# A change to a kernel

A Trainium2 kernel in raw Bass. Each change is traced through the code before it is run; then its result is given, and at the end why.

## The inputs

The reference program's inputs, by name, type and shape:

~~~text
x: float32 [4, 512, 128]
ctx_1024: float32 [4, 77, 128]
itok_BxS_0_1023: int32 [4, 512]
itok_BxS2_0_2047: int32 [4, 77]
mask_Bx1xSxS2_if1: int32 [4, 1, 512, 77]
L0_xattn_W_out: float32 [128, 128]
L0_xattn_b_out: float32 [128]
L0_ffn_W1: float32 [8, 128, 512]
L0_ffn_b1: float32 [8, 512]
L0_ffn_W2: float32 [8, 512, 128]
L0_ffn_b2: float32 [8, 128]
L0_ffn_Wr: float32 [128, 8]
L0_ffn_br: float32 [8]
L1_xattn_W_q: float32 [128, 128]
L1_xattn_b_q: float32 [128]
L1_xattn_W_k: float32 [128, 128]
L1_xattn_b_k: float32 [128]
L1_xattn_W_v: float32 [128, 128]
L1_xattn_b_v: float32 [128]
L1_ffn_router_w: float32 [128, 8]
L1_ffn_router_b: float32 [8]
L1_ffn_sw1: float32 [128, 256]
L1_ffn_sb1: float32 [256]
L1_ffn_sw2: float32 [256, 128]
L1_ffn_sb2: float32 [128]
L1_ffn_rw1: float32 [8, 128, 256]
L1_ffn_rb1: float32 [8, 256]
L1_ffn_rw2: float32 [8, 256, 128]
L1_ffn_rb2: float32 [8, 128]
L2_xattn_q1_w: float32 [128, 128]
L2_xattn_q2_w: float32 [128, 128]
L2_xattn_kv1_w: float32 [256, 128]
L2_xattn_kv2_w: float32 [256, 128]
L2_xattn_proj_w: float32 [128, 128]
L2_xattn_proj_b: float32 [128]
L2_xattn_norm_w: float32 [128]
L2_xattn_lambda_1: float32 [1, 16, 1, 1]
L2_xattn_lambda_2: float32 [1, 16, 1, 1]
L2_ffn_Wg: float32 [128, 8]
L2_ffn_bg: float32 [8]
L2_ffn_W1: float32 [8, 128, 512]
L2_ffn_b1: float32 [8, 512]
L2_ffn_W2: float32 [8, 512, 128]
L2_ffn_b2: float32 [8, 128]
L3_xattn_Wqkv: float32 [384, 128]
L3_xattn_Wout: float32 [128, 128]
L3_xattn_b_out: float32 [128]
L3_xattn_Wgate: float32 [128, 128]
L3_xattn_b_gate: float32 [128]
L3_xattn_gamma: float32 [128]
L3_xattn_beta: float32 [128]
L3_ffn_rms_weight: float32 [128]
L3_ffn_gate_w: float32 [8, 128]
L3_ffn_w1: float32 [8, 448, 128]
L3_ffn_w2: float32 [8, 128, 448]
L3_ffn_w3: float32 [8, 448, 128]
~~~

## The kernel

This version passes the check below. Parts that the changes do not touch are left out, as marked.

~~~python
from contextlib import ExitStack
import numpy as np
import concourse.bass as bass
from concourse import mybir
F32 = mybir.dt.float32
F32R = mybir.dt.float32r
I32 = mybir.dt.int32
U32 = mybir.dt.uint32
ALU = mybir.AluOpType
ACT = mybir.ActivationFunctionType
AX = mybir.AxisListType
P = 128
B, S, K, D = 4, 512, 77, 128
NT = B * S // P
TG = S // P
NG = NT // TG
H, HD = 16, D // 16
# ... lines 18 to 34 left out
TILES = 2 * B * S // SLOTS + E - 1
ROW = D + 1
# ... lines 37 to 61 left out
FFNS = {
# ... lines 63 to 67 left out
PACK = {"L2f": 4 * P + 4 * D + 4 + D, "L3f": 2 * 4 * 112 + 4 * D}
def build(nc, x_in, par_in, mask_in, w_in, out, sorted_x, sorted_y):
    ctx = ExitStack()
    def sb(name, shape, dt=F32):
        return ctx.enter_context(nc.sbuf_tensor(name, shape, dt))
    def under(name, widths, skip=()):
        with ExitStack() as freed:
            tensors = []
            for i, n in enumerate(widths):
                if i < len(skip) and skip[i]:
                    freed.enter_context(nc.sbuf_tensor(f"{name}_skip{i}", [P, skip[i]], F32))
                tensors.append(freed.enter_context(nc.sbuf_tensor(f"{name}{i}", [P, n], F32R)))
            return tensors
    def plain_sem(name):
        return ctx.enter_context(nc.semaphore(name))
    roles = {}
    class Signal:
        def __init__(self, role, total):
            sm, base = roles.get(role) or (ctx.enter_context(nc.semaphore(role)), 0)
            self.sem, self.base, self.total = sm, base, total
            roles[role] = (sm, base + total)
        def at(self, n):
            return self.base + n
    def sem(name, total=1):
        return Signal(name, total)
    with ctx:
        X = sb("X", [P, NT, D])
        q2_low = under("q2_low", [NT * P])[0]
        xn = sb("xn", [P, NT, D])
        x_low = under("x_low", [NT * P])[0]
        xnT = sb("xnT", [P, NT * P])
        x_up = under("x_up", [NT * P])[0]
        qa = sb("qa", [P, NT * P])
        q2_up = under("q2_up", [NT * P])[0]
# ... lines 102 to 107 left out
        regA = sb("regA", [P, 8192])
        kb_0 = under("kb_0", [4 * H * K], skip=[4096])[0]
        kb_2 = under("kb_2", [8 * H * K])[0]
        w_halves = under("w_halves", [4 * 512], skip=[4096 + 4 * H * K])[0]
        halves_3 = under("halves_3", [8 * 4 * 112], skip=[(2 * NT + 16) * ROW + 8 * D])[0]
        halves_2 = under("halves_2", [4 * 512], skip=[4 * PACK["L2f"]])[0]
# ... lines 114 to 120 stand in the diff
        k1T = sb("k1T", [P, B * K])
        k2T = sb("k2T", [P, B * K])
# ... lines 123 to 132 left out
        lam = sb("lam", [P, H])
# ... lines 134 to 173 left out
        PS = ctx.enter_context(nc.psum_tensor("PS", [P, 8, 512], F32))
        def pc(name, rows=P):
            at, n = COLUMN[name]
            return par[0:rows, at:at + n]
# ... lines 178 to 185 left out
        v_step = plain_sem("vector_step")
# ... lines 187 to 192 left out
            def one(self):
                self.n += 1
                return 1
# ... lines 196 to 241 left out
        def kv_stage(tag):
# ... lines 243 to 257 left out
            def bank(i):
                return i - 1 if tag == "L0x" else 6 + i % 2
# ... lines 260 to 316 left out
            def vector_keys(v, st):
                for i, w in enumerate(keysW):
# ... lines 319 to 323 left out
                    elif tag == "L2x":
                        nc.vector.tensor_copy((k1T, k2T)[i][:, :], src).then_inc(kv_read.sem, 1)
                    else:
                        nc.vector.tensor_tensor((k2T, k3T)[i][:, 0:B * K].rearrange("p (b k) -> p b k", b=B),
# ... lines 328 to 333 stand in the diff
            def vector_values(v, st):
                if tag == "L0x":
# ... lines 336 to 382 left out
                    v.wait_ge(kv_first["upper"].sem, kv_first["upper"].at(g + 1))
                    nc.vector.tensor_tensor(x_low[:, cols], xnT[:, cols], x_up[:, cols].bitcast(F32), ALU.subtract)\
                        .then_inc(kv_first["q_ready"].sem, 1)
                vector_blocks(v, st, (0, 1, 2))
            keys_ready = {"L0x": (kv_read, 1), "L1x": (kv_read, 1), "L2x": (kv_read, 2)}.get(tag)
            return dict(parts=parts, pool=pool_ctx if tag == "L3x" else None, tensor_start=tensor_start,
                        vector_start=vector_start, keysT=keysT, kT_ready=keys_ready or (kT_ready, 1),
                        all_read=(kv_read, total))
        def norm_stage(tag, x_ready, twice=False, post=None, before=None):
# ... lines 392 to 394 left out
            xT_psum = sem("xT_psum", NG)
# ... lines 396 to 401 left out
            def vector_functions(v, st):
                def statistics(g):
                    c = slice(TG * g, TG * g + TG)
                    for t in range(TG * g, TG * g + TG):
                        x_ready(v, t)
                        nc.vector.bn_stats(stats[:, t, :], X[:, t, :]).then_inc(v_step, st.one())
                    v.wait_ge(v_step, st.n)
                    for t in range(TG * g, TG * g + TG):
                        nc.vector.bn_aggr(mv[:, t, :], stats[:, t, :]).then_inc(v_step, st.one())
                    v.wait_ge(v_step, st.n)
                    if twice:
                        nc.vector.tensor_scalar(vare[:, 1, c], mv[:, c, 1], 1.0 + LN_EPS, LN_EPS * LN_EPS, ALU.mult, ALU.add)\
                            .then_inc(v_step, st.one())
                    nc.vector.tensor_scalar(vare[:, 0, c], mv[:, c, 1], LN_EPS, None, ALU.add).then_inc(v_step, st.one())
                    v.wait_ge(v_step, st.n)
                    v.sem_inc(var_ready.sem, 1)
                def apply(g):
                    v.wait_ge(rstd_ready.sem, rstd_ready.at(g + 1))
                    for t in range(TG * g, TG * g + TG):
                        dst = qa[:, t * D:t * D + D] if twice else xn[:, t, :]
                        r = rstd[:, 1 if twice else 0, t:t + 1]
                        nc.vector.tensor_scalar(dst, X[:, t, :], mv[:, t, 0:1], r, ALU.subtract, ALU.mult).then_inc(xn_ready.sem, 1)
                return statistics, apply
            def vector_tile(v, st, t):
                statistics, apply = vector_functions(v, st)
                if t % TG == TG - 1 and t < NT - 1:
# ... lines 428 to 437 stand in the diff
                    statistics(g)
                if g:
                    apply(g - 1)
            def vector(v, st):
                statistics, apply = vector_functions(v, st)
                if taken == NG:
                    return
                for g in range(taken, NG + 1):
                    if g < NG:
                        statistics(g)
                    if g > taken:
                        apply(g - 1)
            def pool_group(p, g):
# ... lines 451 to 465 left out
            def transpose_group(pe, g):
                pe.wait_ge(xn_ready.sem, xn_ready.at(TG * (g + 1)))
                if g >= 2:
                    read = upper_ready or xT_ready
                    pe.wait_ge(read.sem, read.at(g - 1))
# ... lines 471 to 474 left out
                last.then_inc(xT_psum.sem, 1)
            def tensor(pe, route=None):
                for g in range(NG - 1 if before == "ffn" else 0, NG):
                    transpose_group(pe, g)
                    if route and g:
# ... lines 480 to 500 stand in the diff
            q_used = sem("q_rotated" if tag == "L3x" else "q_copied", n * NG)
# ... lines 502 to 539 stand in the diff
                    a.wait_ge(q_sum.sem, q_sum.at(g + 1))
                    nc.scalar.activation(x_up[:, c], qb[:, c], ACT.Copy).then_inc(q_up.sem, 1)
            def vector(v, st):
                def lower(g):
                    c = slice(g * 512, g * 512 + 512)
                    v.wait_ge(q_up.sem, q_up.at(g + 1))
                    nc.vector.tensor_tensor(x_low[:, c], qb[:, c], x_up[:, c].bitcast(F32), ALU.subtract)\
                        .then_inc(q_ready.sem, 1)
                for g in range(NG):
                    c = slice(g * 512, g * 512 + 512)
                    v.wait_ge(q_psum.sem, q_psum.at(2 * g + 1))
                    nc.vector.tensor_tensor(qa[:, c], PS[:, 4, :], pc("cos"), ALU.mult).then_inc(q_used.sem, 1)
                    v.wait_ge(q_psum.sem, q_psum.at(2 * g + 2))
                    nc.vector.tensor_tensor(qb[:, c], PS[:, 5, :], pc("sin"), ALU.mult).then_inc(q_used.sem, 1)
                    v.wait_ge(q_used.sem, q_used.at(2 * g + 2))
                    nc.vector.tensor_tensor(qb[:, c], qa[:, c], qb[:, c], ALU.add).then_inc(q_sum.sem, 1)
                    if g:
# ... lines 557 to 562 stand in the diff
            units = NT * sets
            q = [(x_up, x_low), (q2_up, q2_low)]
            scale = {"L0x": float(D) ** -0.5, "L2x": float(HD) ** -0.5, "L3x": 1.0}[tag]
            key_halves = halves_of[tag][:, 0:2 * sets * B * K].rearrange("p (s u n) -> p s u n", s=sets, u=2)
            kb_ready = sem("kb_ready", 2 * sets * B)
            scores_ready = sem("scores", units)
            scores_used = sem("scores_used", units)
            to_shift = sem("to_shift", 0 if sets == 2 else units)
            shifted = sem("shifted_2" if sets == 2 else "shifted", units)
# ... lines 572 to 580 left out
            x_done = sem("x_done", NT)
# ... lines 582 to 621 left out
            def after_unit(u):
                d = u - (sets - 1) - lag
                return d // sets if d >= 0 and d % sets == 0 else None
            def tensor(pe):
# ... lines 626 to 633 stand in the diff
                    for r in range(RG):
                        keys_up, keys_low = (kb[:, s, b % 2, i, HR * r:HR * r + HR, :] for i in range(2))
# ... lines 636 to 669 left out
                    nc.tensor.transpose(PS[:, 7, 0:P], (oc2 if tag == "L2x" else oc)[:, t % 2, :], ident)\
# ... lines 671 to 714 left out
            def vector(v, st):
# ... lines 716 to 775 left out
                def finish(t):
# ... lines 777 to 789 left out
                    nc.vector.tensor_tensor(gdiff[:, t % 2, :], att, xn[:, t, :], ALU.subtract).then_inc(v_step, st.one())
# ... lines 791 to 794 left out
                def gate_out(t):
# ... lines 796 to 798 left out
                    v.wait_ge(v_step, st.n)
# ... lines 800 to 810 stand in the diff
                    done = after_unit(u) if u < units + lag else None
                    if tag == "L3x" and u >= 2:
# ... lines 813 to 827 left out
                        after_nm["vector_tile"](v, st, final)
# ... lines 829 to 832 left out
            def scalar(a, st):
# ... lines 834 to 839 left out
                for u in range(units + lag + (tag == "L3x")):
# ... lines 841 to 845 left out
                    if u < units:
                        for i, blocks in enumerate(groups):
# ... lines 848 to 857 left out
                            if full < width:
                                rows = BLOCKS[-1][2]
                                nc.scalar.activation(hT[0:rows, u % 2, i, full:width], PS[0:rows, bank, full:width],
                                                     ACT.Copy).then_inc(pT_ready.sem, 1)
                    if u + 1 < units:
                        exps(u + 1)
            def spread_keys(p, b, s, i):
                if b >= 2:
                    p.wait_ge(scores_ready.sem, scores_ready.at(sets * TG * (b - 1)))
                keysT = key_halves[:, s, i, b * K:b * K + K].unsqueeze(1).to_broadcast([P, H, K])
# ... lines 868 to 874 stand in the diff
                    src, (up, low) = kv["keysT"][s], (key_halves[:, s, i, :] for i in range(2))
                    if tag == "L3x":
                        nc.gpsimd.tensor_scalar(low, src, float(HD) ** -0.5, None, ALU.mult).then_inc(p_step, st.one())
                        p.wait_ge(p_step, st.n)
                        src = low
                    nc.gpsimd.tensor_scalar(up.bitcast(F32R), src, 1.0, None, ALU.mult).then_inc(p_step, st.one())
# ... lines 881 to 889 stand in the diff
                    nc.gpsimd.tensor_tensor(score[:, u % 3, :, :], score[:, u % 3, :, :],
                                            mx[:, u % 3, :].unsqueeze(2).to_broadcast([P, H, K]), ALU.subtract)\
                        .then_inc(shifted.sem, 1)
                for t in range(NT):
# ... lines 894 to 909 left out
                    if tag == "L2x":
# ... lines 911 to 914 left out
                        nc.gpsimd.tensor_tensor(osr[:, t % 2:t % 2 + 1], oss[:, t % 2:t % 2 + 1], mhalf[:, 0:1],
# ... lines 916 to 922 stand in the diff
            exp_ready = sem("exp", B)
# ... lines 924 to 926 left out
            x_done = sem("x_done", NT)
            def tensor(pe):
                def scores(b):
                    pe.wait_ge(q_ready.sem, q_ready.at(b + 1))
# ... lines 931 to 937 left out
                read, n_read = kv["all_read"]
                pe.wait_ge(read.sem, read.at(n_read))
                scores(0)
# ... lines 941 to 946 stand in the diff
                    last.then_inc(pT_psum.sem, 1)
                    pe.wait_ge(pT_ready.sem, pT_ready.at(b + 1))
                    if b >= 2:
                        pe.wait_ge(x_done.sem, x_done.at(TG * (b - 1)))
# ... lines 951 to 954 left out
            def vector(v, st):
                def shift(b):
                    v.wait_ge(scores_ready.sem, scores_ready.at(b + 1))
                    ps = PS[:, b % 2, 0:TG * K].rearrange("p (j k) -> p j k", j=TG)
                    m = mx[:, b % 2, 0:TG]
                    nc.vector.tensor_reduce(m, ps, AX.X, ALU.max).then_inc(v_step, st.one())
                    v.wait_ge(v_step, st.n)
                    nc.vector.tensor_tensor(score[:, b % 2, 0:TG, :], ps, m.unsqueeze(2).to_broadcast([P, TG, K]),
                                            ALU.subtract).then_inc(shifted.sem, 1)
                shift(0)
                for b in range(B):
                    if b + 1 < B:
                        shift(b + 1)
                    v.wait_ge(exp_ready.sem, exp_ready.at(b + 1))
                    r = rec[:, b % 2, 0:TG]
                    nc.vector.tensor_reduce(r, score[:, b % 2, 0:TG, :], AX.X, ALU.add).then_inc(v_step, st.one())
                    v.wait_ge(v_step, st.n)
                    nc.vector.reciprocal(r, r).then_inc(v_step, st.one())
                    v.wait_ge(v_step, st.n)
                    v.wait_ge(o_psum.sem, o_psum.at(b + 1))
                    for j in range(TG):
                        t = TG * b + j
                        nc.vector.scalar_tensor_tensor(X[:, t, :], PS[:, 4 + b % 2, j * P:j * P + P], r[:, j:j + 1],
                                                       X[:, t, :], ALU.mult, ALU.add).then_inc(x_done.sem, 1)
                        after_nm["vector_tile"](v, st, t)
            def scalar(a, st):
                def exps(b):
                    a.wait_ge(shifted.sem, shifted.at(b + 1))
                    nc.scalar.activation(score[:, b % 2, 0:TG, :], score[:, b % 2, 0:TG, :], ACT.Exp,
                                         scale=float(D) ** -0.5).then_inc(exp_ready.sem, 1)
                exps(0)
                for b in range(B):
                    a.wait_ge(pT_psum.sem, pT_psum.at(b + 1))
                    nc.scalar.activation(hT[0:K, b % 2, 0, :], PS[0:K, 2 + b % 2, :], ACT.Copy).then_inc(pT_ready.sem, 1)
                    if b + 1 < B:
                        exps(b + 1)
# ... lines 991 to 1019 left out
                        nc.tensor.matmul(PS[:, 7, i * P:i * P + P], pc("before"), oh, start=True, stop=True)
# ... lines 1021 to 1041 left out
            def scalar(a, st):
                a.wait_ge(e_in.sem, e_in.at(1))
                nc.scalar.activation(rt[:, 1, :, :], rt[:, 1, :, :], ACT.Exp).then_inc(e_out.sem, 1)
# ... lines 1045 to 1182 left out
        def sparse_route(tag, x_ready):
# ... lines 1184 to 1232 left out
                nc.tensor.matmul(place, pc("before"), onehots[:, :, t0:t1, :], start=True, stop=False)
# ... lines 1234 to 1238 left out
                    nc.tensor.matmul(within, pc("before"), onehots[:, :, t0:t1, :], start=True, stop=False)
# ... lines 1240 to 1247 left out
            def statistics(v, st, g):
                c = slice(TG * g, TG * g + TG)
                for t in range(TG * g, TG * g + TG):
                    x_ready(v, t)
                    nc.vector.bn_stats(stats[:, t, :], X[:, t, :]).then_inc(v_step, st.one())
                v.wait_ge(v_step, st.n)
                for t in range(TG * g, TG * g + TG):
                    nc.vector.bn_aggr(mv[:, t, :], stats[:, t, :]).then_inc(v_step, st.one())
                v.wait_ge(v_step, st.n)
                if tag == "L3f":
                    nc.vector.tensor_scalar(vare[:, 1, c], mv[:, c, 1], 1.0 + RMS_EPS, LN_EPS * RMS_EPS, ALU.mult, ALU.add)\
                        .then_inc(v_step, st.one())
                nc.vector.tensor_scalar(vare[:, 0, c], mv[:, c, 1], LN_EPS, None, ALU.add).then_inc(v_step, st.one())
                v.wait_ge(v_step, st.n)
                v.sem_inc(var_ready.sem, 1)
            def apply(v, st, g):
                v.wait_ge(rstd_ready.sem, rstd_ready.at(g + 1))
                for t in range(TG * g, TG * g + TG):
                    nc.vector.tensor_scalar(rows[:, 0, t, 0:D], X[:, t, :], mv[:, t, 0:1], rstd[:, 1 if tag == "L3f" else 0, t:t + 1],
                                            ALU.subtract, ALU.mult).then_inc(rows_ready.sem, 1)
# ... lines 1268 to 1340 left out
                    nc.vector.tensor_copy(ids, pc("row_ids").rearrange("p (a t) -> p a t", a=2)).then_inc(ids_ready.sem, 1)
# ... lines 1342 to 1460 left out
            return dict(logits_group=logits_group, ranks_unit=ranks_unit, rows_read=rows_read, logits_read=logits_read,
                        ranks_read=ranks_read, tensor_rows=tensor_rows, tensor_logits=tensor_logits, tensor_ranks=tensor_ranks,
# ... lines 1463 to 1469 stand in the diff
                if f:
# ... lines 1471 to 1475 left out
            halves = (halves_3 if gated else halves_2)[:, :].rearrange("p (b m u h) -> p b m u h", b=2, m=mats, u=2)
            x_slots, y_slots, pack_slots, y_back = tile_rows[tag], tile_out[tag], packs[tag], returned[tag]
            y_bank, x_bank = (6, 7) if gated else (4, 3)
            per_pack = [len(range(i, TILES, 4)) for i in range(4)]
# ... lines 1480 to 1482 left out
            y_scattered = [sem(f"y_scattered{i}", 32 * per_pack[i]) for i in range(4)]
            y_back_loaded = [sem(f"y_back_loaded{g}", 32) for g in range(NG)]
# ... lines 1485 to 1492 left out
            h_ready = sem("tile_h_gated" if gated else "tile_h", TILES * chunks)
# ... lines 1494 to 1496 left out
            x_done = sem("moe_x_done", NT)
# ... lines 1498 to 1501 left out
                return pack_slots[0:rows, i % 4, mats * hid:mats * hid + chunks * D].rearrange("p (c d) -> p c d", c=chunks)
# ... lines 1503 to 1508 stand in the diff
                    if i >= 4:
                        sp.wait_ge(y_ready.sem, y_ready.at(i - 3))
                    sp.dma_start(pack_slots[:, i % 4, :], w_in[tag][0][:, bass.ds(experts[i], 1), :].rearrange("p o c -> p (o c)"))\
                        .then_inc(pack_loaded[i % 4].sem, 16)
                def load_rows(i):
                    if i >= 8:
                        sp.wait_ge(y_scattered[i % 4].sem, y_scattered[i % 4].at(32 * (i // 4 - 1)))
# ... lines 1516 to 1539 left out
                    if i + 2 < TILES:
                        load_rows(i + 2)
# ... lines 1542 to 1551 stand in the diff
                    if i:
                        pe.wait_ge(xT_low.sem, xT_low.at(i))
                    for j in range(2):
                        last = nc.tensor.transpose(PS[:, x_bank, j * P:j * P + P], x_slots[:, i % 8, j, 0:D], ident)
                    last.then_inc(xT_psum.sem, 1)
# ... lines 1557 to 1595 left out
            def scalar(a, st):
# ... lines 1597 to 1628 left out
                for i in range(TILES):
# ... lines 1630 to 1635 left out
                    if gated:
                        a.wait_ge(y_psum.sem, y_psum.at(i + 1))
                        if i >= 4:
# ... lines 1639 to 1644 stand in the diff
                    for t in range(TG * g, TG * g + TG):
                        nc.scalar.activation(y_back[:, 1, t, :], y_back[:, 1, t, :], ACT.Copy, scale=gate[:, 1, t:t + 1])\
# ... lines 1647 to 1709 left out
            def pool(p, st):
                def lower_weights(i):
                    if gated:
                        p.wait_ge(w_up_ready.sem, w_up_ready.at(i + 1))
                        nc.gpsimd.tensor_tensor(halves[:, i % 2, 0, 1, :], firsts(i)[0], halves[:, i % 2, 0, 0, :].bitcast(F32),
                                                ALU.subtract).then_inc(w_low[0].sem, 1)
                lower_weights(0)
                lower_weights(1)
                for i in range(TILES):
# ... lines 1719 to 1721 left out
                    for j in range(2):
                        at = x_slots[:, i % 8, j, D:D + 1].bitcast(U32)
                        nc.gpsimd.indirect_dma_start(sorted_y, bass.IndirectOffsetOnAxis(ap=at, axis=0), y_slots[:, i % 4, j, :], None,
# ... lines 1725 to 1730 stand in the diff
        def ffn_stage(tag, nm, ro, kv=None, after_nm=None):
            kv_parts = kv["parts"] if kv else {}
# ... lines 1733 to 1736 left out
            upper_ready, logits_read, x_first = nm["upper_ready"], ro["logits"], ro["x_first"]
            c = FFNS[tag]
            n_e, chunks, rows, gated = c["experts"], c["chunks"], c["rows"], c["gated"]
            w1, w3, w2 = views(tag)
            steps = n_e * NG
            h_psum = sem("h_psum", steps * chunks)
            h_ready = sem("h_gated" if gated else "h", steps * chunks)
# ... lines 1744 to 1747 left out
            y_used = sem("y_used", TG * steps)
            if gated:
                s_ready = sem("silu", steps * chunks)
            def tensor(pe):
# ... lines 1752 to 1786 left out
                pe.wait_ge(upper_ready.sem, upper_ready.at(NG))
                hidden(0)
                ro["tensor_counts"](pe)
                for n in range(steps):
                    if n + 1 < steps:
                        hidden(n + 1)
                    output(n)
# ... lines 1794 to 1801 stand in the diff
                ro["scalar"](a, st)
                for i in range(steps * chunks):
                    n, k = i // chunks, i % chunks
                    if n == 3 and k == 0:
                        ro["scalar_b2"](a, st)
                    if k == 0:
                        kv_part("scalar", n, a, st)
                    a.wait_ge(h_psum.sem, h_psum.at(i + 1))
                    if gated:
                        if i >= 2:
                            a.wait_ge(h_ready.sem, h_ready.at(i - 1))
                        nc.scalar.activation(gact[0:rows, i % 2, :], PS[0:rows, i % 2, :], c["act"]).then_inc(s_ready.sem, 1)
                    else:
                        if k == 0 and n >= 2:
                            a.wait_ge(y_psum.sem, y_psum.at(n - 1))
                        col = (n // NG) * chunks + k
                        nc.scalar.activation(hT[:, n % 2, k, :], PS[:, i % 4, :], c["act"],
                                             bias=pc(f"{tag}_b1")[:, col:col + 1]).then_inc(h_ready.sem, 1)
            def vector(v, st):
# ... lines 1821 to 1839 left out
                for n in range(steps):
# ... lines 1841 to 1848 left out
                    for j in range(TG):
                        t = TG * g + j
                        if n >= NG:
                            v.wait_ge(y_used.sem, y_used.at(TG * (n - NG) + j + 1))
                        nc.vector.scalar_tensor_tensor(X[:, t, :], PS[:, 4 + n % 2, j * P:j * P + P],
                                                       wts[:, t, e:e + 1], X[:, t, :], ALU.mult, ALU.add)\
# ... lines 1855 to 1861 stand in the diff
                    p.wait_ge(h_psum.sem, h_psum.at(chunks * NG * (e - 1)))
                ws = [w1, w3] if gated else [w1]
                for m, w in enumerate(ws):
                    nc.gpsimd.tensor_copy(halves[:, e % 2, m, 0, :], w[:, e, :]).then_inc(p_step, st.one())
                p.wait_ge(p_step, st.n)
                for m, w in enumerate(ws):
                    ins = nc.gpsimd.tensor_tensor(halves[:, e % 2, m, 1, :], w[:, e, :],
                                                  halves[:, e % 2, m, 0, :].bitcast(F32), ALU.subtract)
                    ins.then_inc(*((w_split.sem, 1) if w is ws[-1] else (p_step, st.one())))
                p.wait_ge(p_step, st.n)
            def pool_early(p, st):
                split_weights(p, st, 0)
            def pool(p, st):
                for g in range(NG):
                    p.wait_ge(upper_ready.sem, upper_ready.at(g + 1))
                    p.wait_ge(logits_read.sem, logits_read.at(g + 1))
                    cols = slice(g * 512, g * 512 + 512)
                    nc.gpsimd.tensor_tensor(x_low[:, cols], xnT[:, cols], upper[:, cols].bitcast(F32), ALU.subtract)\
                        .then_inc(x_split.sem, 1)
                for e in range(1, n_e):
# ... lines 1882 to 1888 stand in the diff
            nc.vector.memset(vaug[:, :, H:H + 1, 0:HD], 0.0).then_inc(v_step, st.one())
# ... lines 1890 to 1904 left out
        stages.append(dict(vector=constants_vector, pool=constants_pool))
# ... lines 1906 to 1910 left out
        stages.append(dict(tensor=tensor_start))
        def after(sm, base=0):
# ... lines 1913 to 1915 left out
        def add(st):
            stages.append({k: st.get(k) for k in ("tensor", "vector", "scalar", "pool")})
            return st
# ... lines 1919 to 1921 left out
        for layer in range(4):
            tag = f"L{layer}x"
            next_norm = {}
            if layer == 0:
                kv = kv_stage(tag)
                nm = add(norm_stage(tag, x_ready))
                kv_first.update(upper=nm["upper_ready"], q_ready=sem("x_lower", NG))
# ... lines 1929 to 1931 left out
                add(dict(pool=at["pool_keys"]))
                add(at)
            else:
# ... lines 1935 to 1952 stand in the diff
            x_dones.append(at["x_done"])
            x_ready = after(at["x_done"])
# ... lines 1955 to 1960 stand in the diff
                ff = ffn_stage(tag, nm, route_stage(tag, nm["ready"]), kv, norm_after_ffn)
# ... lines 1962 to 1968 stand in the diff
            x_ready = after(ff["x_done"], ff["base"])
        final = sem("x_final", NT)
# ... lines 1971 to 2001 left out
    scale = n_out / n_in
    inv = 1.0 / scale
    kernel_scale = max(inv, 1.0)
    at = (np.arange(n_out, dtype=np.float64) + 0.5) * inv - 0.5
# ... lines 2006 to 2011 left out
def tables():
    pos = np.arange(128, dtype=np.float64)
    dist = np.abs(pos[None, :] - pos[:, None])
    bias = np.exp(-dist * 0.1) - dist * 0.05
# ... lines 2016 to 2026 left out
    wrap = np.arange(K + P)[None, :] % K == np.arange(K)[:, None]
    before = np.arange(P)[:, None] < np.arange(P)[None, :]
    return dict(ident=np.eye(P), heads=heads, headsc=heads * float(HD) ** -0.5, hmask=hmask, wrap=wrap, before=before, ones=np.ones((P, P)), cos=cos, sin=sin, tbias=tb,
# ... lines 2030 to 2036 stand in the diff
    import concourse.bacc as bacc
    from concourse.bass_utils import run_bass_kernel_spmd
    a = {k: np.asarray(v) for k, v in inp.items()}
# ... lines 2040 to 2055 left out
        L1x_bq=col(a["L1_xattn_b_q"]), L1x_bk=col(a["L1_xattn_b_k"]), L1x_bv=row(a["L1_xattn_b_v"]),
# ... lines 2057 to 2068 left out
    for name, (at, n) in COLUMN.items():
# ... lines 2070 to 2078 left out
        at = 0
# ... lines 2080 to 2098 left out
    for f, ws in w.items():
# ... lines 2100 to 2105 left out
    sorted_y = nc.dram_tensor("sorted_y", (2 * B * S, D), F32).ap()
# ... lines 2107 to 2111 left out
~~~

## The check

Each version is built for the chip and then run in the instruction-level simulator with its race detector on. The run must end, and the outputs must be finite and agree with the reference within bounds. A version can fail by a data race, a semaphore race, a deadlock, NaN or inf, wrong values, a read of memory that it has not written, or a refusal by the build. The simulator fills memory that was never written with NaN and refuses most reads of bytes that still belong to an earlier tile.

## Change 1, to the kernel above

~~~diff
--- before.py
+++ after.py
@@ -114,7 +114,7 @@
         regB = sb("regB", [P, 11264])
         kb_of = {tag: kb[:, :].rearrange("p (s b u h k) -> p s b u h k", b=2, u=2, h=H, k=K)
                  for tag, kb in (("L0x", kb_0), ("L2x", kb_2), ("L3x", kb_3))}
-        halves_of = {"L0x": regB[:, NT * K:4096], "L2x": regB[:, 8 * H * K:], "L3x": regA[:, 4 * H * K:]}
+        halves_of = {"L0x": regB[:, NT * K:4096], "L2x": regA[:, 2 * NT * ROW:], "L3x": regB[:, 4 * PACK["L2f"] + 4 * 512:]}
         vaug = sb("vaug", [K, B, H + 1, VW])
         vblk = sb("vblk", [P, B, NHM * VW])
         vfull = sb("vfull", [P, B, H * VW])
@@ -328,6 +328,11 @@
                                                 src.rearrange("p (b k) -> p b k", b=B),
                                                 pc(("cos", "sin")[i])[:, 0:K].unsqueeze(1).to_broadcast([P, B, K]),
                                                 ALU.mult).then_inc(kv_read.sem, 1)
+                if tag == "L2x":
+                    nc.vector.tensor_tensor(lam[:, :], pc("L2x_lam1"), pc("L2x_lam2"), ALU.subtract).then_inc(v_step, st.one())
+                    v.wait_ge(v_step, st.n)
+                    nc.vector.tensor_scalar(lam[:, :], lam[:, :], 0.1, None, ALU.add).then_inc(v_step, st.one())
+                    v.wait_ge(v_step, st.n)
                 if tag == "L3x":
                     v.wait_ge(kv_read.sem, kv_read.at(first_k + 2))
                     nc.vector.tensor_tensor(k2T[:, :], k2T[:, :], k3T[:, 0:B * K], ALU.add).then_inc(kT_ready.sem, 1)
@@ -428,10 +433,6 @@
                     statistics(t // TG)
                 if t % TG == 0 and t:
                     apply(t // TG - 1)
-            def vector_group(v, st, g):
-                statistics, apply = vector_functions(v, st)
-                statistics(g)
-                apply(g)
             def vector_staggered(v, st, g):
                 statistics, apply = vector_functions(v, st)
                 if g < NG:
@@ -480,21 +481,23 @@
                         route(pe, g - 1)
                 if route:
                     route(pe, NG - 1)
+            def scalar_group(a, g):
+                a.wait_ge(xT_psum.sem, xT_psum.at(g + 1))
+                cols = slice(g * 512, g * 512 + 512)
+                scale, bias = post or (1.0, 0.0)
+                nc.scalar.activation(xnT[:, cols], PS[:, bank + g % 2, :], ACT.Identity, scale=scale,
+                                     bias=bias).then_inc(xT_ready.sem, 1)
+                if upper is not None:
+                    nc.scalar.activation(upper[:, cols], PS[:, bank + g % 2, :], ACT.Identity,
+                                         scale=scale, bias=bias).then_inc(upper_ready.sem, 1)
             def scalar(a, st):
                 for g in range(NG):
-                    a.wait_ge(xT_psum.sem, xT_psum.at(g + 1))
-                    cols = slice(g * 512, g * 512 + 512)
-                    scale, bias = post or (1.0, 0.0)
-                    nc.scalar.activation(xnT[:, cols], PS[:, bank + g % 2, :], ACT.Identity, scale=scale,
-                                         bias=bias).then_inc(xT_ready.sem, 1)
-                    if upper is not None:
-                        nc.scalar.activation(upper[:, cols], PS[:, bank + g % 2, :], ACT.Identity,
-                                             scale=scale, bias=bias).then_inc(upper_ready.sem, 1)
-            return dict(vector=vector, pool=pool, tensor=tensor, scalar=scalar, ready=xT_ready, upper_ready=upper_ready, xn_ready=xn_ready,
-                        vector_tile=vector_tile, vector_group=vector_group, vector_staggered=vector_staggered, pool_group=pool_group,
+                    scalar_group(a, g)
+            return dict(scalar_group=scalar_group, vector=vector, pool=pool, tensor=tensor, scalar=scalar, ready=xT_ready, upper_ready=upper_ready, xn_ready=xn_ready,
+                        vector_tile=vector_tile, vector_staggered=vector_staggered, pool_group=pool_group,
                         plain_ready=plain_ready,
                         transpose_group=transpose_group)
-        def proj_stage(tag, xT_ready):
+        def proj_stage(tag, xT_ready, ff):
             ws = {"L1x": ["L1x_wq"], "L2x": ["L2x_q1", "L2x_q2"], "L3x": ["L3x_q", "L3x_qr"]}[tag]
             n = len(ws)
             q_psum = sem("q_psum", n * NG)
@@ -502,38 +505,44 @@
             q_up = sem("q_upper", {"L1x": 0, "L2x": 2 * NG, "L3x": NG}[tag])
             q_sum = sem("q_sum", NG if tag == "L3x" else 0)
             q_ready = sem("q_ready", NG if tag == "L3x" else 0)
+            def bank(i):
+                return {"L1x": 2 + i % 2, "L2x": (0 if i < 4 else 4) + i % 2, "L3x": 4 + i % 2}[tag]
+            def tensor_group(pe, g):
+                pe.wait_ge(xT_ready.sem, xT_ready.at(g + 1))
+                for s in range(n):
+                    i = n * g + s
+                    if i == 0 and tag != "L3x":
+                        read, n_read = ff["hidden_read"]
+                        pe.wait_ge(read.sem, read.at(n_read))
+                    if i == 4 and tag == "L2x":
+                        read, n_read = ff["sums_read"]
+                        pe.wait_ge(read.sem, read.at(n_read))
+                    elif i >= 2:
+                        pe.wait_ge(q_used.sem, q_used.at(i - 1))
+                    nc.tensor.matmul(PS[:, bank(i), :], pc(ws[s]), xnT[:, g * 512:g * 512 + 512],
+                                     start=True, stop=True).then_inc(q_psum.sem, 1)
             def tensor(pe):
                 for g in range(NG):
-                    pe.wait_ge(xT_ready.sem, xT_ready.at(g + 1))
-                    for s in range(n):
-                        i = n * g + s
-                        if i >= 2:
-                            pe.wait_ge(q_used.sem, q_used.at(i - 1))
-                        nc.tensor.matmul(PS[:, 4 + i % 2, :], pc(ws[s]), xnT[:, g * 512:g * 512 + 512],
-                                         start=True, stop=True).then_inc(q_psum.sem, 1)
+                    tensor_group(pe, g)
             if tag == "L1x":
-                def scalar(a, st):
-                    for i in range(NG):
-                        a.wait_ge(q_psum.sem, q_psum.at(i + 1))
-                        nc.scalar.activation(qa[:, i * 512:i * 512 + 512], PS[:, 4 + i % 2, :], ACT.Identity,
-                                             bias=pc("L1x_bq")).then_inc(q_used.sem, 1)
-                return dict(tensor=tensor, scalar=scalar, ready=q_used, per=n)
+                def scalar_group(a, g):
+                    a.wait_ge(q_psum.sem, q_psum.at(g + 1))
+                    nc.scalar.activation(qa[:, g * 512:g * 512 + 512], PS[:, bank(g), :], ACT.Identity,
+                                         bias=pc("L1x_bq")).then_inc(q_used.sem, 1)
+                return dict(tensor_group=tensor_group, scalar_group=scalar_group, vector_group=None, ready=q_used, per=n)
             if tag == "L2x":
-                def scalar(a, st):
-                    for i in range(2 * NG):
-                        g, s = i // 2, i % 2
-                        a.wait_ge(q_psum.sem, q_psum.at(i + 1))
-                        nc.scalar.activation((x_up, q2_up)[s][:, g * 512:g * 512 + 512], PS[:, 4 + i % 2, :], ACT.Copy)\
+                def scalar_group(a, g):
+                    for s in range(2):
+                        a.wait_ge(q_psum.sem, q_psum.at(2 * g + s + 1))
+                        nc.scalar.activation((x_up, q2_up)[s][:, g * 512:g * 512 + 512], PS[:, bank(2 * g + s), :], ACT.Copy)\
                             .then_inc(q_up.sem, 1)
-                def vector(v, st):
-                    for i in range(2 * NG):
-                        g, s = i // 2, i % 2
+                def vector_group(v, g):
+                    for s in range(2):
                         c = slice(g * 512, g * 512 + 512)
-                        v.wait_ge(q_up.sem, q_up.at(i + 1))
-                        v.wait_ge(q_psum.sem, q_psum.at(2 * g + 2))
-                        nc.vector.tensor_tensor((x_low, q2_low)[s][:, c], PS[:, 4 + i % 2, :],
+                        v.wait_ge(q_up.sem, q_up.at(2 * g + s + 1))
+                        nc.vector.tensor_tensor((x_low, q2_low)[s][:, c], PS[:, bank(2 * g + s), :],
                                                 (x_up, q2_up)[s][:, c].bitcast(F32), ALU.subtract).then_inc(q_used.sem, 1)
-                return dict(tensor=tensor, scalar=scalar, vector=vector, ready=q_used, per=2)
+                return dict(tensor_group=tensor_group, scalar_group=scalar_group, vector_group=vector_group, ready=q_used, per=2)
             def scalar(a, st):
                 for g in range(NG):
                     c = slice(g * 512, g * 512 + 512)
@@ -557,6 +566,26 @@
                         lower(g - 1)
                 lower(NG - 1)
             return dict(tensor=tensor, scalar=scalar, vector=vector, ready=q_ready, per=1)
+        def projections_tensor(pe, nm, pj):
+            pj["tensor_group"](pe, 0)
+            nm["transpose_group"](pe, 2)
+            pj["tensor_group"](pe, 1)
+            nm["transpose_group"](pe, 3)
+            pj["tensor_group"](pe, 2)
+            pj["tensor_group"](pe, 3)
+        def projections_scalar(a, nm, pj):
+            nm["scalar_group"](a, 0)
+            for g in range(1, NG):
+                nm["scalar_group"](a, g)
+                pj["scalar_group"](a, g - 1)
+            pj["scalar_group"](a, NG - 1)
+        def projections_vector(v, st, nm, pj):
+            if pj["vector_group"]:
+                pj["vector_group"](v, 0)
+            nm["vector_staggered"](v, st, NG)
+            if pj["vector_group"]:
+                for g in range(1, NG):
+                    pj["vector_group"](v, g)
         def attention_stage(tag, q_ready, q_per, kv, after_nm, route=None, plain_ready=None):
             kb = kb_of[tag]
             sets = 2 if tag == "L2x" else 1
@@ -626,8 +655,8 @@
                 def scores(u):
                     t, s = tile_of(u), u % sets
                     b = t // TG
-                    pe.wait_ge(q_ready.sem, q_ready.at(q_per * (b + 1)))
-                    pe.wait_ge(kb_ready.sem, kb_ready.at(2 * (sets * b + s + 1)))
+                    pe.wait_ge(q_ready.sem, q_ready.at(max(q_per * (b + 1), 4 if tag == "L2x" else 0)))
+                    pe.wait_ge(kb_ready.sem, kb_ready.at(2 * sets * (b + 1) if b == 0 else 2 * (sets * b + s + 1)))
                     if u:
                         pe.wait_ge(scores_used.sem, scores_used.at(u))
                     (up, low), c = q[s], slice(t * P, t * P + P)
@@ -800,11 +829,6 @@
                     v.wait_ge(residual.sem, residual.at(t + 1))
                     nc.vector.scalar_tensor_tensor(X[:, t, :], d, 0.5, X[:, t, :], ALU.mult, ALU.add)\
                         .then_inc(x_done.sem, 1)
-                if tag == "L2x":
-                    nc.vector.tensor_tensor(lam[:, :], pc("L2x_lam1"), pc("L2x_lam2"), ALU.subtract).then_inc(v_step, st.one())
-                    v.wait_ge(v_step, st.n)
-                    nc.vector.tensor_scalar(lam[:, :], lam[:, :], 0.1, None, ALU.add).then_inc(v_step, st.one())
-                    v.wait_ge(v_step, st.n)
                 maxima(0)
                 maxima(1)
                 for u in range(units + lag + (tag == "L3x")):
@@ -868,7 +892,7 @@
                 nc.gpsimd.tensor_tensor(kb[:, s, b % 2, i, :, :], keysT,
                                         pc("heads").unsqueeze(2).to_broadcast([P, H, K]), ALU.mult)\
                     .then_inc(kb_ready.sem, 1)
-            def pool_keys(p, st):
+            def pool_key_halves(p, st):
                 keys, n_keys = kv["kT_ready"]
                 p.wait_ge(keys.sem, keys.at(n_keys))
                 for s in range(sets):
@@ -881,9 +905,13 @@
                     p.wait_ge(p_step, st.n)
                     nc.gpsimd.tensor_tensor(low, src, up, ALU.subtract).then_inc(p_step, st.one())
                 p.wait_ge(p_step, st.n)
+            def pool_first_keys(p, i):
                 for s in range(sets):
-                    for i in range(2):
-                        spread_keys(p, 0, s, i)
+                    spread_keys(p, 0, s, i)
+            def pool_keys(p, st):
+                pool_key_halves(p, st)
+                for i in range(2):
+                    pool_first_keys(p, i)
             def pool(p, st):
                 def shift(u):
                     p.wait_ge(to_shift.sem, to_shift.at(u + 1))
@@ -916,7 +944,7 @@
                                                 ALU.pow).then_inc(rms_ready.sem, 1)
                     if route:
                         route["pool_tile"](p, st, t)
-            return dict(tensor=tensor, vector=vector, scalar=scalar, pool=pool, pool_keys=pool_keys, x_done=x_done)
+            return dict(tensor=tensor, vector=vector, scalar=scalar, pool=pool, pool_keys=pool_keys, pool_key_halves=pool_key_halves, pool_first_keys=pool_first_keys, x_done=x_done)
         def single_stage(tag, q_ready, kv, after_nm):
             scores_ready = sem("scores", B)
             shifted = sem("shifted", B)
@@ -941,6 +969,8 @@
                 for b in range(B):
                     if b + 1 < B:
                         scores(b + 1)
+                    if b == 0:
+                        pe.wait_ge(q_ready.sem, q_ready.at(B))
                     pe.wait_ge(exp_ready.sem, exp_ready.at(b + 1))
                     for j in range(TG):
                         last = nc.tensor.transpose(PS[0:K, 2 + b % 2, j * P:j * P + P], score[:, b % 2, j, :], ident)
@@ -1463,7 +1493,7 @@
                         scalar_rows=scalar_rows, vector_middle=vector_middle, vector_end=vector_end,
                         pool_tile=pool_tile, late=dict(tensor=late_tensor, scalar=late_scalar, vector=late_vector, pool=late_pool),
                         empties_ready=empties_ready, tiles_ready=tiles_ready, gates_ready=gates_ready, scattered=scattered, emptied=emptied)
-        def sparse_stage(tag, ro, kv=None, after_nm=None):
+        def sparse_stage(tag, ro, kv=None, after_nm=None, keys=None):
             kv_parts = kv["parts"] if kv else {}
             def kv_part(engine, step, *args):
                 f = kv_parts.get(engine, {}).get(step)
@@ -1503,6 +1533,8 @@
             def biases(i):
                 at = mats * hid + chunks * D
                 return pack_slots[:, i % 4, at:at + chunks], pack_slots[:, i % 4, at + chunks:at + chunks + D]
+            def y_rows(i, g):
+                return sorted_y[i * NT * P:(i + 1) * NT * P, :].rearrange("(p t) d -> p t d", t=NT)[:, TG * g:TG * g + TG, :]
             def sync(sp):
                 SPE = mybir.EngineType.SP
                 def load_pack(i):
@@ -1542,10 +1574,7 @@
                 for i in range(4):
                     sp.wait_ge(y_scattered[i].sem, y_scattered[i].at(32 * per_pack[i]))
                 for g in range(NG):
-                    for i in range(2):
-                        r = (i * NT + TG * g) * P
-                        sp.dma_start(y_back[:, i, TG * g:TG * g + TG, :],
-                                     sorted_y[r:r + TG * P, :].rearrange("(t p) d -> p t d", p=P)).then_inc(y_back_loaded[g].sem, 16)
+                    sp.dma_start(y_back[:, 0, TG * g:TG * g + TG, :], y_rows(0, g)).then_inc(y_back_loaded[g].sem, 16)
             def tensor(pe):
                 def turn(i):
                     pe.wait_ge(x_slot_loaded[i % 8].sem, x_slot_loaded[i % 8].at(16 * (i // 8 + 1)))
@@ -1639,6 +1668,10 @@
                             a.wait_ge(y_scattered[i % 4].sem, y_scattered[i % 4].at(32 * (i // 4)))
                         nc.scalar.activation(y_slots[:, i % 4, :, :], PS[:, y_bank, 0:2 * D].rearrange("p (j d) -> p j d", j=2), ACT.Copy)\
                             .then_inc(y_ready.sem, 1)
+                for i in range(4):
+                    a.wait_ge(y_scattered[i].sem, y_scattered[i].at(32 * per_pack[i]))
+                for g in range(NG):
+                    nc.scalar.dma_start(y_back[:, 1, TG * g:TG * g + TG, :], y_rows(1, g)).then_inc(y_back_loaded[g].sem, 16)
                 a.wait_ge(ro["gates_ready"].sem, ro["gates_ready"].at(1))
                 for g in range(NG):
                     a.wait_ge(y_back_loaded[g].sem, y_back_loaded[g].at(32))
@@ -1725,6 +1758,10 @@
                                                      bounds_check=2 * B * S - 1, oob_is_err=False).then_inc(y_scattered[i % 4].sem, 16)
                     if i == 6 and kv and kv["pool"]:
                         kv["pool"](p, st)
+                    if i == 15 and kv:
+                        keys["halves"](p, st)
+                    if i in (17, 19) and kv:
+                        keys["spread"](p, (i - 17) // 2)
                 for i in range(4):
                     p.wait_ge(y_scattered[i].sem, y_scattered[i].at(32 * per_pack[i]))
             return dict(tensor=tensor, vector=vector, scalar=scalar, pool=pool, sync=sync, x_done=x_done, base=0)
@@ -1794,8 +1831,10 @@
                     if n == 1:
                         ro["tensor_b2"](pe)
                     kv_part("tensor", n, pe)
-                    if after_nm and n - (steps - NG) >= 1:
-                        after_nm["transpose_group"](pe, n - (steps - NG) - 1)
+                    if after_nm and n - (steps - NG) >= 2:
+                        after_nm["transpose_group"](pe, n - (steps - NG) - 2)
+                if after_nm:
+                    after_nm["tensor_end"](pe)
             def scalar(a, st):
                 if tag == "L0f":
                     a.wait_ge(par_in_2, 16)
@@ -1855,7 +1894,7 @@
                             .then_inc(y_used.sem, 1)
                     kv_part("vector", n, v, st)
                     if after_nm and n >= steps - NG:
-                        after_nm["vector_group"](v, st, g)
+                        after_nm["vector_staggered"](v, st, g)
             def split_weights(p, st, e):
                 p.wait_ge(w_loaded[tag][w_third(tag, e)], 48 if gated else 32)
                 if e >= 2:
@@ -1882,7 +1921,8 @@
                     split_weights(p, st, e)
                     if e == 3 and kv and kv["pool"]:
                         kv["pool"](p, st)
-            return dict(tensor=tensor, vector=vector, scalar=scalar, pool=pool, pool_early=pool_early, x_done=y_used, base=TG * NG * (n_e - 1))
+            return dict(tensor=tensor, vector=vector, scalar=scalar, pool=pool, pool_early=pool_early, x_done=y_used, base=TG * NG * (n_e - 1),
+                        hidden_read=(h_ready, steps * chunks), sums_read=(y_used, TG * steps))
         stages = []
         def constants_vector(v, st):
             nc.vector.memset(vaug[:, :, :, HD:VW], 1.0).then_inc(v_step, st.one())
@@ -1935,18 +1975,21 @@
                 nm = norm_stage(tag, x_ready, layer == 3,
                                 (pc("L3x_gamma"), pc("L3x_beta")) if layer == 3 else None, before="ffn")
                 norm_after_ffn.update(nm)
-                keys = {}
+                pj = proj_stage(tag, nm["ready"], ff)
+                if layer == 2:
+                    add(dict(pool=lambda p, st, k=keys: k["whole"](p, st)))
                 if layer == 3:
-                    add(dict(pool=lambda p, st, k=keys: k["pool"](p, st)))
-                add(nm)
-                pj = add(proj_stage(tag, nm["ready"]))
-                if layer == 2:
-                    add(dict(pool=lambda p, st, k=keys: k["pool"](p, st)))
+                    add(nm)
+                    add(pj)
+                else:
+                    norm_after_ffn["tensor_end"] = lambda pe, nm=nm, pj=pj: projections_tensor(pe, nm, pj)
+                    add(dict(scalar=lambda a, st, nm=nm, pj=pj: projections_scalar(a, nm, pj),
+                             vector=lambda v, st, nm=nm, pj=pj: projections_vector(v, st, nm, pj), pool=nm["pool"]))
                 if layer >= 2:
                     route_x = {}
                     route = sparse_route(f"L{layer}f", lambda v, t, r=route_x: r["ready"](v, t))
                     at = add(attention_stage(tag, pj["ready"], pj["per"], kv, next_norm, route, nm["plain_ready"]))
-                    keys["pool"] = at["pool_keys"]
+                    keys.update(whole=at["pool_keys"], halves=at["pool_key_halves"], spread=at["pool_first_keys"])
                     route_x["ready"] = after(at["x_done"])
                 else:
                     at = add(single_stage(tag, pj["ready"], kv, next_norm))
@@ -1955,6 +1998,7 @@
             tag = f"L{layer}f"
             kv = kv_stage(f"L{layer + 1}x") if layer < 3 else None
             norm_after_ffn = {} if layer < 3 else None
+            keys = {}
             if layer < 2:
                 nm = norm_stage(tag, x_ready, before="attention")
                 next_norm.update(nm)
@@ -1962,7 +2006,7 @@
                 add(dict(pool=ff["pool_early"]))
                 add({k: nm[k] for k in ("vector", "scalar", "pool")})
             else:
-                ff = sparse_stage(tag, route, kv, norm_after_ffn)
+                ff = sparse_stage(tag, route, kv, norm_after_ffn, keys)
                 add(route["late"])
                 sparse_syncs.append(ff["sync"])
             add(ff)
@@ -2030,7 +2074,7 @@
                 iota=np.tile(np.arange(E), (P, 1)), thresholds=np.tile(SLOTS * np.arange(E), (P, E)),
                 earlier=np.tile((np.arange(E)[None, :] < np.arange(E + 1)[:, None]).reshape(1, -1), (P, 1)),
                 tile_number=np.tile(np.arange(TILES), (P, 1)), region_start=np.tile(REGION * np.arange(E), (P, 1)),
-                row_ids=np.arange(2 * NT)[None, :] * P + np.arange(P)[:, None])
+                row_ids=np.arange(2 * NT)[None, :] // NT * NT * P + np.arange(2 * NT)[None, :] % NT + NT * np.arange(P)[:, None])
 def rotated_rows(w):
     return np.concatenate([w.reshape(H, 2, HD // 2, D)[:, 1:2], w.reshape(H, 2, HD // 2, D)[:, 0:1]], axis=1).reshape(D, D)
 def kernel(**inp):
~~~

### Trace

1. Inventory, in diff order.
   - `halves_of`: L2x halves go to regA at 2·16·129 = 4128, L3x halves to regB at 4·1156 + 2048 = 6672.
   - `lam` arithmetic moves from the attention vector code to `vector_keys` of L2x.
   - norm_stage: `vector_group` removed, `scalar_group` split out of `scalar`.
   - proj_stage: per-group functions, new banks (L1x 2/3; L2x 0/1, then 4/5), waits on `hidden_read` and `sums_read`, and new waits in L2x `vector_group`.
   - `projections_tensor/scalar/vector` interleave norm and projection.
   - attention `scores` waits for at least 4 on L2x, and for all b=0 keys.
   - `pool_keys` split in two; the single stage waits `q_ready.at(B)` at b == 0.
   - sparse stage: `y_rows`, y_back loads divided between SP and ACT, key work at i = 15, 17, 19.
   - ffn_stage: transposes one step later, `tensor_end`, staggered norm, two extra returned counts.
   - Layer loop rewired; `row_ids` changed.

2. Sizes of the moved halves. L2x needs 2·2·4·77 = 1232 columns: 4128 + 1232 = 5360 of 8192. L3x needs 616: 6672 + 616 = 7288 of 11264. `halves_2` is regB 4624 to 6672, ending where the L3x halves begin. The slices fit. Whether L1f weights or `y_back` share the new places or `kb_3` is decided by left-out lines.

3. `lam`: each of the two operations is followed by `v.wait_ge(v_step, st.n)`, and the earlier position is on the same vector queue, before attention reads it. Closed.

4. Can the interleaving deadlock? During the last four FFN steps the vector runs statistics 0, then statistics 1 with apply 0, and so on up to apply 2. PE runs transposes 0 and 1 in the loop, then p0, T2, p1, T3, p2, p3. ACT runs n0, n1, p0, n2, p1, n3, p2, p3. Vector runs p0, apply 3, p1, p2, p3.
   - PE p0 needs n0, which needs T0: done. T2 needs apply 2 and n0: done.
   - PE p1 on L2x has i = 2, 3 and waits `q_used` 1 and 2, from vector p0, which needs ACT p0 after n1. T1 is already issued. It proceeds.
   - T3 needs `xn_ready` 16 from apply 3, after vector p0. It proceeds.
   - i = 7 waits `q_used` 6, from vector p2. It proceeds.
   No cycle.

5. Banks of the projections. L2x i = 0..3 use 0, 1, 0, 1; i = 2 waits for count 1, the read of i = 0. i = 4 and 5 use 4 and 5; i = 4 waits `sums_read`, the FFN's last `y_used`, and i = 6 waits count 5, the read of i = 4. The `elif` leaves i = 4 without a `q_used` wait, but bank 4 has no earlier projection. On L1x, banks 2 and 3 are followed by score transposes in 2 + b%2, and the new `q_ready.at(B)` at b == 0 stands in front of them. ACT and vector both read a L2x bank, but vector waits for `q_up` of that unit, so they do not collide. Closed.

6. Which SBUF does L2x `vector_group` write? It writes `(x_low, q2_low)[s][:, c]`. The helper `under` allocates inside `with ExitStack() as freed`, so its space is released on return and the next `sb` occupies it. The order is `xn = sb(...)`, `x_low = under("x_low", [NT * P])`, `xnT = sb("xnT", [P, NT * P])`. Both are 2048 four-byte columns, so `x_low[:, c]` and `xnT[:, c]` are the same bytes. Likewise `q2_low` lies on `xn`.

7. Does a matmul still read `xnT[:, c]` when `x_low[:, c]` is written? In `tensor_group` with g = 0, i = 0 and i = 1 both take `xnT[:, 0:512]` as moving operand, incrementing `q_psum` to 1 and 2. Vector with s = 0 waits only `q_up.at(1)`. ACT gives that count after `q_psum.at(1)`, hence after matmul i = 0. It then writes `x_low[:, 0:512]`, the bytes that matmul i = 1 reads.
   The old code had `v.wait_ge(q_psum.sem, q_psum.at(2 * g + 2))` before both subtractions, so both matmuls had finished. The new function lacks that line. The suspicion is whether another wait replaces it.

8. Test of replacements. Before vector p0 come FFN sums and norm statistics, none of which follows matmul i = 1. ACT's wait for q_psum 2 comes only with s = 1, after its increment of `q_up` to 1. PE issues i = 1 behind i = 0, but issue is not completion, and the vector engine has no wait on it; the Trainium skill says engines run independently and synchronise only through semaphores.
   Middle trip g = 1: i = 3 waits `q_used` 2, while vector s = 0 waits `q_up` 3, from matmul i = 2 alone. Matmul i = 3 reads `xnT[:, 512:1024]` while those bytes may be overwritten.
   Last trip g = 3: i = 7 waits `q_used` 6, from group 2, and vector s = 0 waits `q_up` 7; same gap. All four groups have an unordered PE read and vector write.

9. The s = 1 write into `q2_low`, over `xn` tiles of group g: transposes of group g preceded matmul i = 2g+1 through `xT_psum` and `xT_ready`, so PE's reads are ordered. This one closes.

10. Remaining places. Key halves: `pool_first_keys(p, i)` loops s inside, so counts come i-major; the new wait of 2·sets at b = 0 covers all four. y_back: two DMAs per group raise `y_back_loaded[g]` to 32, and consumers wait for 32. `row_ids` gives half·2048 + t + 16p, matching `"(p t) d -> p t d"` with t = 16 per p. ACT waits for all scatters before its loads. The keys dictionary is filled before the emitted functions run, as the lambdas bind it.

11. Weighing. The order of progress and the counts hold. The fault met is in the L2x projection: the dropped wait for the second matmul leaves `xnT` read by PE against the vector's `x_low` write over the same bytes, on every schedule unordered. Stale or mixed q values would be a consequence, but the race detector reports the missing order first. Unseen overlaps of the moved key buffers would be of the same class. Forecast: a data race.

Verdict before the run: it fails with a data race (chance of passing: 4 in 100).

### Result

The version failed with a data race.

~~~text
RaceCondition: Single-core race (core 0)
WRITE(x_low0) without proper synchronization with prior op READ(xnT) which is PE instruction #2197, but this WRITE is only synchronized with PE instructions through #2196.
Prior Instruction I-4374 :  PE Matmult out=[dt.float32@PS_set+512:[[4096, 128], [1, 512]]] in=[dt.float32@xnT_set:[[2048, 128], [1, 512]], dt.float32@par_set+2442:[[6226, 128], [1, 128]]] start_tensor_calc=True stop_tensor_calc=True tile_size=(128, 128) tile_position=(0, 0)  update:S[q_psum]++1
Current Instruction I-10132 : DVE TensorTensor wait:S[q_upper]>=1 out=[dt.float32r@x_low0_set:[[2048, 128], [1, 512]]] in=[dt.float32@PS_set:[[4096, 128], [1, 512]], dt.float32@x_up0_set:[[2048, 128], [1, 512]]] op=AluOpType.subtract  update:S[q_copied]++1
~~~

## Trying a fix

Steps 7 and 8 found it. The message's WRITE of `x_low0` is the subtraction at g = 0, s = 0, behind `q_upper` >= 1 and so PE #2196; PE #2197 is matmul i = 1, reading `xnT`. A repair can restore the wait for `q_psum.at(2 * g + 2)`.

~~~diff
--- before.py
+++ after.py
@@ -541,4 +541,5 @@
                         c = slice(g * 512, g * 512 + 512)
                         v.wait_ge(q_up.sem, q_up.at(2 * g + s + 1))
+                        v.wait_ge(q_psum.sem, q_psum.at(2 * g + 2))
                         nc.vector.tensor_tensor((x_low, q2_low)[s][:, c], PS[:, bank(2 * g + s), :],
                                                 (x_up, q2_up)[s][:, c].bitcast(F32), ALU.subtract).then_inc(q_used.sem, 1)
~~~

Both matmuls of a group now finish before its slice of `xnT` is overwritten. No cycle arises: matmuls 2g and 2g + 1 need at most `q_used` 2g, which the previous vector groups supply, and i = 4 needs only the completed FFN sums. L3x already waits for both products through `q_sum`, and L1x writes `qa`. The remaining risk is an overlap of the moved key halves that left-out lines decide; a pass is likely. Chance of passing: 86 in 100.

The patched version passed the check.

The run confirms that the added wait clears the reported race, and it ends without deadlock; the patched version was not run on a chip. It cures the fault and gives up the overlap of the s = 0 subtraction with the group's second matmul. At s = 1 the `q_up` wait already implied it. "i = 4 needs only the completed FFN sums" is false: `tensor_group` also waits `xT_ready.at(3)` there.

## Why change 1 failed

A write must be ordered after every earlier read of its bytes, under whatever name they are read. The rule comes from the overlay of `x_low` on `xnT` and from the message; the Trainium skill's architecture page adds that unsynced access to the same memory is a real hazard. Before the change, one wait for both products stood in front of both subtractions. A chip could compute the second query set from overwritten inputs.

The trace in hindsight. The forecast was right, by the right cause. Steps 6 to 8 decided it and hold. One entry of step 1 is false: it lists new waits in the L2x `vector_group`, but the diff adds none there; it keeps a `q_up` wait and drops the `q_psum` wait, as step 7 says. The failing run reported the g = 0 case only; the gaps at the other three groups follow from the same lines. Step 2 left the sharing of the moved key buffers to left-out lines; the check of the patched version reports no fault there.

To carry over. When a loop over matmuls is regrouped and a wait disappears, check every reader of the bytes that the next write covers, including readers under another name laid over the same space; a wait for the first reader does not by itself cover the second.
